# A change to a kernel

A Trainium2 kernel in raw Bass. Each change is traced through the code before it is run; then its result is given, and at the end why.

## The inputs

The reference program's inputs, by name, type and shape:

~~~text
x: float32 [128, 64, 128]
ctx_1024: float32 [128, 64, 128]
fside_1xSxS2_0: float32 [1, 64, 64]
g_xattn: float32 [2]
g_ffn: float32 [2]
L0_xattn_igate_kernel: float32 [384, 4]
L0_xattn_igate_bias: float32 [4]
L0_xattn_fgate_kernel: float32 [384, 4]
L0_xattn_fgate_bias: float32 [4]
L0_xattn_rms_scale: float32 [32]
L0_ffn_wg: float32 [128, 8]
L0_ffn_w1: float32 [8, 128, 512]
L0_ffn_b1: float32 [8, 512]
L0_ffn_w2: float32 [8, 512, 128]
L0_ffn_b2: float32 [8, 128]
L1_xattn_W1: float32 [128, 128]
L1_xattn_b1: float32 [128]
L1_xattn_W2: float32 [128, 128]
L1_xattn_b2: float32 [128]
L1_ffn_CB: float32 [128, 128]
L1_ffn_SCB: float32 [128]
L1_ffn_bias: float32 [128]
~~~

## The kernel

This version passes the check below. Parts that the changes do not touch are left out, as marked.

~~~python
from contextlib import ExitStack
import concourse.bass as bass
from concourse import mybir
F32 = mybir.dt.float32
BF16 = mybir.dt.bfloat16
I32 = mybir.dt.int32
ALU = mybir.AluOpType
ACT = mybir.ActivationFunctionType
AX = mybir.AxisListType.X
P = 128
GT = 4
GW = GT * P
LN_EPS = 1e-5
MASKED = -1e30
def nth(g, k, n):
    return g * n + k
def need(eng, sem, value):
    if isinstance(value, int) and value <= 0:
        return
    eng.wait_ge(sem, value)
def hold(eng, sem, value, go):
    if not isinstance(value, int):
        value = eng.to_reg(value)
        eng.wait_ge(go, 1)
    need(eng, sem, value)
def over_groups(eng, groups, stages, body):
    def step(half, parity, static):
        at = []
        for s in range(stages):
            back = s - parity
            h, q = (half, parity - s) if back <= 0 else (half - (back + 1) // 2, (parity - s) % 2)
            g = h * 2 + q
            at.append(None if static and not 0 <= g < groups else (g, h, q))
        body(at)
    first = (stages + 1) // 2
    for k in range(2 * first):
# ... lines 37 to 42 left out
class Norms:
    def __init__(self, name, sb, sem, go):
        self.go = go
        self.stats = sb(f"{name}_stats", [P, 2 * GT, 6])
        self.mv = sb(f"{name}_mv", [P, 2 * GT, 2])
        self.ve = sb(f"{name}_ve", [P, 2 * GT])
        self.log = sb(f"{name}_log", [P, 2 * GT])
        self.y0 = sb(f"{name}_y0", [P, 2 * GT])
        self.t = sb(f"{name}_t", [P, 2, 2 * GT])
        self.rstd = sb(f"{name}_rstd", [P, 2 * GT])
        self.stats_done = sem(f"{name}_stats_done")
        self.mv_done = sem(f"{name}_mv_done")
        self.ve_done = sem(f"{name}_ve_done")
        self.log_done = sem(f"{name}_log_done")
        self.y0_done = sem(f"{name}_y0_done")
        self.newton = sem(f"{name}_newton")
        self.applied = [sem(f"{name}_applied{i}") for i in range(2)]
    @staticmethod
    def span(parts):
        return slice(parts[0][0] * GT, (parts[-1][0] + 1) * GT)
    def dve_stats(self, dve, k, parts):
        for i, wait, tile in parts:
            wait()
            for t in range(GT):
                last = dve.bn_stats(self.stats[:, i * GT + t, :], tile(t))
        last.then_inc(self.stats_done, 1)
        hold(dve, self.stats_done, k + 1, self.go)
        for i, _, _ in parts:
            for t in range(GT):
                last = dve.bn_aggr(self.mv[:, i * GT + t, :], self.stats[:, i * GT + t, :])
        last.then_inc(self.mv_done, 1)
        c = self.span(parts)
        dve.wait_ge(self.mv_done, k + 1)
        dve.tensor_scalar(self.ve[:, c], self.mv[:, c, 1], LN_EPS, None, ALU.add).then_inc(self.ve_done, 1)
    def act_guess(self, act, k, parts):
        c = self.span(parts)
        act.wait_ge(self.ve_done, k + 1)
        act.activation(self.log[:, c], self.ve[:, c], ACT.Ln).then_inc(self.log_done, 1)
        act.wait_ge(self.log_done, k + 1)
        act.activation(self.y0[:, c], self.log[:, c], ACT.Exp, scale=-0.5).then_inc(self.y0_done, 1)
    def dve_newton(self, dve, k, parts):
        c = self.span(parts)
        dve.wait_ge(self.y0_done, k + 1)
        dve.tensor_tensor(self.t[:, 0, c], self.y0[:, c], self.y0[:, c], ALU.mult).then_inc(self.newton, 1)
        dve.wait_ge(self.newton, nth(k, 1, 3))
        dve.scalar_tensor_tensor(out=self.t[:, 1, c], in0=self.t[:, 0, c], scalar=-0.5, in1=self.ve[:, c],
                                 op0=ALU.mult, op1=ALU.mult).then_inc(self.newton, 1)
        dve.wait_ge(self.newton, nth(k, 2, 3))
        dve.scalar_tensor_tensor(out=self.rstd[:, c], in0=self.t[:, 1, c], scalar=1.5, in1=self.y0[:, c],
                                 op0=ALU.add, op1=ALU.mult).then_inc(self.newton, 1)
    def dve_apply(self, dve, k, i, out, tile):
        dve.wait_ge(self.newton, nth(k, 3, 3))
        for t in range(GT):
            j = i * GT + t
            last = dve.tensor_scalar(out(t), tile(t), self.mv[:, j, 0:1], self.rstd[:, j:j + 1],
                                     ALU.subtract, ALU.mult)
        last.then_inc(self.applied[i], 1)
def step_of(at):
    s = next(s for s, here in enumerate(at) if here)
    return at[s][0] + s
def flamingo(nc, x, ctx_1024, fside, g_xattn, g_ffn, igate_kernel, igate_bias, fgate_kernel, fgate_bias,
             rms_scale, wg, w1, b1, w2, b2, pw1, pb1, pw2, pb2, CB, SCB, cbias, out):
    NB, S, D = x.shape
    N = NB * S
    NH = igate_kernel.shape[1]
    HD = D // NH
    E = wg.shape[1]
    F = w1.shape[2]
    FC = F // P
    CAP = max((N + E - 1) // E, 4)
    NT = N // P
    NG = N // GW
    BG = GW // S
    R = GT * NH
    HA = HD + 1
    assert D == P and S == P // 2 and CAP == 2 * GW and E * CAP == N and R == 16 and NG == 2 * E
    ctx = ExitStack()
    with ctx:
        def sb(name, shape, dt=F32):
            return ctx.enter_context(nc.sbuf_tensor("s_" + name, shape, dt))
        def sem(name):
            return ctx.enter_context(nc.semaphore(name))
        m_dram = [nc.dram_tensor(f"m_scratch{i}", (2, R * S), F32, kind="Internal").ap() for i in range(2)]
        slots_x = nc.dram_tensor("slots_x", (2 * N, D), F32, kind="Internal").ap()
        slots_y = nc.dram_tensor("slots_y", (N, D), F32, kind="Internal").ap()
        ident = sb("ident", [P, P])
        tri = sb("tri", [P, P])
        tri_b = sb("tri_b", [P, P], BF16)
        ones_b = sb("ones_b", [P, P], BF16)
        cap = sb("cap", [P, S])
        prio = sb("prio", [P, E])
        prio_i = sb("prio_i", [P, E], I32)
        trash_i = sb("trash_i", [P, NT], I32)
        trash = sb("trash", [P, NT])
        carry = sb("carry", [P, 2, E])
        carry_i = sb("carry_i", [P, E], I32)
        reset = sb("reset", [R, P])
        kq = sb("kq", [P, 2 * NH])
        kk = sb("kk", [P, 2 * NH])
        kv = sb("kv", [P, 2 * NH])
        kc = sb("kc", [P, 2 * NH])
        gate_bias = sb("gate_bias", [P, 2 * NH])
# ... lines 145 to 174 left out
        xn1 = sb("xn1", [P, GT, D])
# ... lines 176 to 188 left out
        ex = sb("ex", [P, 2, R * S])
# ... lines 190 to 225 left out
        bank = [ctx.enter_context(nc.psum_tensor(f"bank{i}", [P, 512], F32)) for i in range(2)]
        heads = ctx.enter_context(nc.psum_tensor("heads", [P, 4, 512], F32))
        bank += [None] * 4 + [ctx.enter_context(nc.psum_tensor(f"bank{i}", [P, 512], F32)) for i in (6, 7)]
        par_in = sem("par_in")
        iotas = sem("iotas")
        consts = sem("consts")
# ... lines 232 to 238 left out
        xt1_done = sem("xt1_done")
# ... lines 240 to 257 left out
        l_done = sem("l_done")
        lcap_done = sem("lcap_done")
# ... lines 260 to 314 left out
        stored = [sem(f"stored{i}") for i in range(2)]
        ln12, ln34 = (Norms(name, sb, sem, consts) for name in ("ln12", "ln34"))
        x_rows = x.rearrange("b s d -> (b s) d").rearrange("(t p) d -> p t d", p=P)
        ctx_rows = ctx_1024.rearrange("b s d -> (b s) d").rearrange("(t p) d -> p t d", p=P)
        out_rows = out.rearrange("b s d -> (b s) d").rearrange("(t p) d -> p t d", p=P)
        slots_rows = slots_x.rearrange("(t p) d -> p t d", p=P)
        y_rows = slots_y.rearrange("(t p) d -> p t d", p=P)
        w1_rows = w1.rearrange("e m f -> m e f")
        w2_rows = w2.rearrange("e (c f) m -> f e c m", f=P)
        def tiles(g):
            return bass.ds(g * GT, GT)
        def xtile(g):
            return lambda t: xs[:, bass.ds(g * GW + t * P, P)]
        def xgroup(g):
            return xs[:, bass.ds(g * GW, GW)]
        def one_row(v):
            return v.rearrange("(a n) -> a n", a=1)
        CONSTS = 24
        block = ctx.enter_context(nc.Block())
        setup_loads = [
            (kq[:, 0:NH], igate_kernel[0:D, :]), (kq[:, NH:], fgate_kernel[0:D, :]),
            (kk[:, 0:NH], igate_kernel[D:2 * D, :]), (kk[:, NH:], fgate_kernel[D:2 * D, :]),
            (kv[:, 0:NH], igate_kernel[2 * D:, :]), (kv[:, NH:], fgate_kernel[2 * D:, :]),
            (gate_bias[:, 0:NH], one_row(igate_bias).to_broadcast([P, NH])),
            (gate_bias[:, NH:], one_row(fgate_bias).to_broadcast([P, NH])),
            (gx[:, :], one_row(g_xattn).to_broadcast([P, 2])),
            (gf[:, :], one_row(g_ffn).to_broadcast([P, 2])),
            (rmsb[:, :], one_row(rms_scale).to_broadcast([P, HD])),
            (wg_sb[:, :], wg), (pw1_sb[:, :], pw1), (pw2_sb[:, :], pw2), (cb_sb[:, :], CB),
            (rows[0:E * FC, :], b1.rearrange("e (c f) -> (e c) f", f=P)),
            (rows[32:33, :], one_row(pb1)), (rows[33:34, :], one_row(pb2)), (rows[34:35, :], one_row(SCB)),
            (cbias_b[:, :], one_row(cbias).to_broadcast([P, P])),
            (mask[0:S, :], fside[0]), (mask[S:P, :], fside[0]),
        ]
        PARAMS = 16 * len(setup_loads)
        FILL = 2 * GW
# ... lines 351 to 353 left out
        def _(sp):
            def load(g, half, q):
                if not isinstance(g, int) or g >= 2:
                    hold(sp, ct_done, g - 1, consts)
                    hold(sp, vaug_done, g - 1, consts)
                sp.dma_start(xgroup(g).rearrange("p (t d) -> p t d", t=GT), x_rows[:, tiles(g), :]).then_inc(x_in[q], 16)
                sp.dma_start(ctxb[:, q, :, :], ctx_rows[:, tiles(g), :]).then_inc(ctx_in[q], 16)
            def spread_max(g, half, q):
                hold(sp, mrow_done, g + 1, consts)
                sp.dma_start(m_dram[q].rearrange("b (r i) -> r b i", i=S),
                             mrow[:, q, :].rearrange("r (b i) -> r b i", b=2)).then_inc(m_out[q], 16)
                hold(sp, m_out[q], half * 16 + 16, consts)
                hold(sp, l_done, g - 1, consts)
                for b in range(2):
                    sp.dma_start(mb[b * S:(b + 1) * S, q, :],
                                 m_dram[q][b:b + 1, :].to_broadcast([S, R * S])).then_inc(m_in[q], 16)
            load(0, 0, 0)
            sp.wait_ge(consts, 2)
# ... lines 372 to 390 left out
            for e in range(E):
                sp.dma_start(b2b[:, e, :], one_row(b2[e]).to_broadcast([P, D])).then_inc(par_in, 16)
            def load_w(e, half, q):
                hold(sp, y_ps, e * 2 - 2, consts)
                sp.dma_start(w1_sb[:, q, :], w1_rows[:, e, :]).then_inc(w_in[q], 16)
                sp.dma_start(w2_sb[:, q, :, :], w2_rows[:, e, :, :]).then_inc(w_in[q], 16)
            def load_xe(s, half, q):
                hold(sp, xet_ps, s - 1, consts)
                sp.dma_start(xe[:, q, :, :], slots_rows[:, tiles(s), :]).then_inc(xe_in[q], 16)
            def store_y(s, half, q):
                hold(sp, y_done, s + 1, consts)
                sp.dma_start(y_rows[:, tiles(s), :], ye[:, q, :, :]).then_inc(y_out[q], 16)
# ... lines 403 to 421 left out
            def load_v(g, half, q):
                hold(sp, o3_ps, g - 1, consts)
                sp.dma_start(ctxv[:, q, :, 0:D], ctx_rows[:, tiles(g), :]).then_inc(v_in[q], 16)
                sp.dma_start(kpr[:, q, :], kpt[:, bass.ds(g * GW, GW)]).then_inc(kpr_in[q], 16)
            def store(g, half, q):
                hold(sp, xo_done, g + 1, consts)
                sp.dma_start(out_rows[:, tiles(g), :], xo[:, q, :, :]).then_inc(stored[q], 16)
# ... lines 429 to 439 left out
        def _(pool):
            done = 0
            def step(ins):
                nonlocal done
                done += 1
                ins.then_inc(consts, 1)
                pool.wait_ge(consts, done)
            step(pool.memset(zeros, 0.0))
            step(pool.memset(rows[:, :], 0.0))
            step(pool.memset(qbd, 0.0))
            step(pool.memset(ident[:, :], 0.0))
            step(pool.affine_select(out=ident[:, :], in_=ident[:, :], compare_op=ALU.not_equal, fill=1.0, base=0,
                                    pattern=[[-1, P]], channel_multiplier=1))
            step(pool.memset(tri[:, :], 1.0))
            step(pool.affine_select(out=tri[:, :], in_=tri[:, :], compare_op=ALU.is_ge, fill=0.0, base=0,
                                    pattern=[[1, P]], channel_multiplier=-1))
            step(pool.tensor_copy(tri_b[:, :], tri[:, :]))
            step(pool.memset(tri[0:S, S:P], 0.0))
            step(pool.memset(cap[:, :], 0.0))
            for b in range(2):
                half = cap[b * S:(b + 1) * S, :]
                step(pool.affine_select(out=half, in_=half, compare_op=ALU.is_ge, fill=MASKED, base=0,
                                        pattern=[[1, S]], channel_multiplier=-1))
            step(pool.memset(reset[:, :], 0.0))
            step(pool.memset(reset[:, :].rearrange("r (b i) -> r b i", b=2)[:, :, 0:1], -1e38))
            step(pool.memset(ones_b[:, :], 1.0))
            step(pool.memset(onehot[:, :, :], 0.0))
            step(pool.memset(vaug[:, :, :, :, HD:HA], 1.0))
            step(pool.memset(ctxv[:, :, :, D:D + 1], 1.0))
            step(pool.iota(prio_i[:, :], pattern=[[-1, E]], base=E, channel_multiplier=0))
            step(pool.iota(trash_i[:, :], pattern=[[P, NT]], base=N, channel_multiplier=1))
            step(pool.iota(carry_i[:, :], pattern=[[CAP, E]], base=-1, channel_multiplier=0))
            step(pool.tensor_copy(prio[:, :], prio_i[:, :]))
            step(pool.tensor_copy(trash[:, :], trash_i[:, :]))
            step(pool.tensor_copy(carry[:, 0, :], carry_i[:, :]))
            assert done == CONSTS
            def exponents(g, half, q):
                hold(pool, m_in[q], half * 32 + 32, consts)
                hold(pool, a_done, g + 1, consts)
                hold(pool, cw_done, nth(g - 1, 0, GT), consts)
                pool.tensor_tensor(ex[:, q, :].rearrange("p (r i) -> p r i", i=S),
                                   am[:, q, :].unsqueeze(2).to_broadcast([P, R, S]),
                                   mb[:, q, :].rearrange("p (r i) -> p r i", i=S),
                                   ALU.subtract).then_inc(l_done, 1)
            def add_heads(g, half, q):
                hold(pool, hs_done, g + 1, consts)
                pool.tensor_tensor(hs[:, q, :, :], hs[:, q, :, :],
                                   head_w[:, :].unsqueeze(1).to_broadcast([P, GT, D]), ALU.mult).then_inc(hsw_done, 1)
                hold(pool, hsw_done, g + 1, consts)
                pool.tensor_tensor(xgroup(g), xgroup(g), hs[:, q, :, :].rearrange("p t d -> p (t d)"),
                                   ALU.add).then_inc(x1_done, 1)
            def scatter(g, half, q):
                hold(pool, slot_done, g + 1, consts)
                if isinstance(g, int) and g == 0:
                    pool.wait_ge(filled, 16 * (NT * D // FILL))
                for t in range(GT):
                    pool.indirect_dma_start(out=slots_x, out_offset=bass.IndirectOffsetOnAxis(ap=sidx[:, q, t:t + 1], axis=0),
                                            in_=xn2[:, q, t, :], in_offset=None).then_inc(scattered[q], 16)
            def first_pass(at):
                _, two, three, _, five = at
                if five:
                    scatter(*five)
                if two:
                    exponents(*two)
                if three:
                    add_heads(*three)
# ... lines 506 to 518 left out
            def add_bias(g, half, q):
                hold(pool, x3_done, g + 1, consts)
                hold(pool, xo_done, g - 1, consts)
                pool.tensor_tensor(xb[:, q, :, :], xgroup(g).rearrange("p (t d) -> p t d", t=GT),
                                   fbias[:, :].unsqueeze(1).to_broadcast([P, GT, D]), ALU.add).then_inc(xb_done, 1)
            def last_pass(at):
                one, _, _, _, five = at
                if one:
                    gather(*one)
                if five:
                    add_bias(*five)
            over_groups(pool, NG, 5, last_pass)
        @block.scalar
        def _(act):
# ... lines 533 to 535 left out
            def keys(g, half, q):
                act.wait_ge(ct_done, g + 1)
                act.activation(kt[:, q, :], bank[1][:, :], ACT.Copy).then_inc(kt_done, 1)
            def projected_keys(g, half, q):
                hold(act, kp_done, g + 1, consts)
                act.activation(kpt[:, bass.ds(g * GW, GW)], bank[1][:, :], ACT.Identity,
                               bias=pc[:, 0:1]).then_inc(kpt_done, 1)
            def values(g, half, q):
                act.wait_ge(ctx_in[q], half * 16 + 16)
                need(act, pv_done, nth(g - 2, GT, GT))
                act.activation(vaug[:, q, :, :, 0:HD], ctxb[:, q, :, :].rearrange("p t (h d) -> p t h d", h=NH),
                               ACT.Copy).then_inc(vaug_done, 1)
            def queries(g, half, q):
                act.wait_ge(xt1_done, g + 1)
                act.activation(qt[:, :], bank[0][:, :], ACT.Copy).then_inc(qt_done, 1)
            def queries_by_head(g, half, q):
                for h in range(NH):
                    hp = slice(h * HD, (h + 1) * HD)
                    act.activation(qbd[hp, q, :].rearrange("p (b h i) -> p b h i", b=BG, h=NH)[:, :, h, :],
                                   bank[0][hp, :].rearrange("p (b i) -> p b i", b=BG), ACT.Copy).then_inc(qbd_done, 1)
            def soft_part(g, half, q):
                act.wait_ge(gate_steps, nth(g, 2, 3))
                act.activation(eneg[:, :], negabs[:, :], ACT.Exp).then_inc(gate_act, 1)
                act.wait_ge(gate_act, nth(g, 1, 2))
                act.activation(softp[:, :], eneg[:, :], ACT.Ln, bias=1.0).then_inc(gate_act, 1)
            def exp_m(g, half, q):
                act.wait_ge(mtok_done, g + 1)
                need(act, n_done, nth(g - 2, 1, 4))
                act.activation(em[:, q, :], mtok[:, :], ACT.Exp, scale=-1.0).then_inc(em_done, 1)
            def decays(g, half, q):
                act.wait_ge(lcap_done, g + 1)
                act.activation(ex[:, q, :], ex[:, q, :], ACT.Exp).then_inc(ex_done, 1)
            def squares(g, half, q):
                act.wait_ge(n_done, nth(g, 1, 4))
                act.activation(sq[:, :, :, :],
                               heads[:, :, NH * S:NH * (S + HA)].rearrange("p t (h d) -> p t h d", d=HA)[:, :, :, 0:HD],
                               ACT.Square).then_inc(sq_done, 1)
            def rms_guess(g, half, q):
                act.wait_ge(z_done, nth(g, 1, 4))
                act.activation(zz[:, 1, :], zz[:, 0, :], ACT.Ln).then_inc(z_act, 1)
                act.wait_ge(z_act, nth(g, 1, 2))
                act.activation(zz[:, 2, :], zz[:, 1, :], ACT.Exp, scale=-0.5).then_inc(z_act, 1)
            def routed_rows(g, half, q):
                act.wait_ge(xt2_ps, g + 1)
                act.activation(xt2[:, :], bank[7][:, :], ACT.Copy).then_inc(xt2_done, 1)
            def route_exp(g, half, q):
                act.wait_ge(route, nth(g, 2, 6))
                act.activation(rt[:, 1, :, :], rt[:, 0, :, :], ACT.Exp).then_inc(route_act, 1)
            def first_pass(at):
                one, two, three, four = at
                norms = [(i,) for i, here in enumerate((one, four)) if here]
                if norms:
                    ln12.act_guess(act, step_of(at), norms)
                if one:
                    keys(*one)
                if two:
                    exp_m(*two)
                    values(*two)
                if four:
                    routed_rows(*four)
                if one:
                    projected_keys(*one)
                if three:
                    squares(*three)
                    rms_guess(*three)
                if four:
                    route_exp(*four)
                if one:
# ... lines 604 to 611 left out
            def gelu(s, e):
                for c in range(FC):
                    hold(act, h_ps, nth(s, c + 1, FC), consts)
                    if c == 0:
                        hold(act, y_ps, s - 1, consts)
                    col = cols[:, bass.ds(e * FC + c, 1)]
                    act.activation(ht[:, s_par, c, :], heads[:, c, :], ACT.Gelu_apprx_tanh,
                                   bias=col).then_inc(h_done, 1)
            s_par = 0
            for s in range(2):
# ... lines 622 to 627 left out
            def queries3(g, half, q):
                act.wait_ge(q3_ps, g + 1)
                need(act, qp_ps, g)
                act.activation(qt3[:, :], bank[0][:, :], ACT.Copy).then_inc(q3_done, 1)
            def projected_queries(g, half, q):
                act.wait_ge(qp_ps, g + 1)
                act.activation(qp[:, q, :], bank[1][:, :], ACT.Identity, bias=pc[:, 0:1]).then_inc(qp_done, 1)
            def probabilities(g, half, q):
                act.wait_ge(sm_steps, nth(g, 3, 3))
                need(act, prt_ps, g)
                act.activation(pr[:, :, :], sm[:, 1, :, :], ACT.Exp).then_inc(pr_done, 1)
            def turned_probabilities(g, half, q):
                act.wait_ge(prt_ps, g + 1)
                need(act, o3_ps, g)
                act.activation(prt[:, :, :].rearrange("p u n -> p (u n)"), heads[:, 1, 0:2 * P], ACT.Copy).then_inc(prt_done, 1)
            def rows4(g, half, q):
                act.wait_ge(xt4_ps, g + 1)
                need(act, f_out_ps, g)
                act.activation(xt4[:, :], bank[6][:, :], ACT.Copy).then_inc(xt4_done, 1)
            def last_pass(at):
                one, two, three, four, five = at
                if four:
# ... lines 650 to 664 left out
        def _(pe):
            pe.wait_ge(consts, CONSTS)
            pe.wait_ge(par_in, PARAMS)
            pe.transpose(bank[0][:, 0:40], rows[0:40, :], ident[0:40, 0:40]).then_inc(pe_setup, 1)
# ... lines 669 to 674 left out
            def turn_context(g, half, q):
                pe.wait_ge(ctx_in[q], half * 16 + 16)
                need(pe, kpt_done, g)
                for t in range(GT):
                    last = pe.transpose(bank[1][:, t * P:(t + 1) * P], ctxb[:, q, t, :], ident[:, :])
                last.then_inc(ct_done, 1)
            def project_keys(g, half, q):
                pe.wait_ge(kt_done, g + 1)
                pe.matmul(bank[1][:, :], pa[:, :], kt[:, q, :], start=True, stop=True).then_inc(kp_done, 1)
            def turn_queries(g, half, q):
                pe.wait_ge(ln12.applied[0], g + 1)
                need(pe, qbd_done, NH * g)
                for t in range(GT):
                    last = pe.transpose(bank[0][:, t * P:(t + 1) * P], xn1[:, t, :], ident[:, :])
                last.then_inc(xt1_done, 1)
            def gate_products(g, half, q):
                pe.wait_ge(qt_done, g + 1)
                need(pe, mtok_done, g)
                for t in range(GT):
                    o = bank[6][:, t * 2 * NH:(t + 1) * 2 * NH]
                    pe.matmul(o, qt[:, t * P:(t + 1) * P], kq[:, :], start=True, stop=False)
                    last = pe.matmul(o, kt[:, q, t * P:(t + 1) * P], kc[:, :], start=False, stop=True)
                last.then_inc(gates_ps, 1)
            def forget_sums(g, half, q):
                pe.wait_ge(gate_steps, nth(g, 3, 3))
                pe.matmul(bank[6][:, 64:64 + R], tri[:, :], logf[:, :], start=True, stop=True).then_inc(f_ps, 1)
            def turn_a(g, half, q):
                pe.wait_ge(a_done, g + 1)
                pe.transpose(bank[6][0:R, 128:256], am[:, q, :], ident[:, :]).then_inc(at_ps, 1)
            def turn_maxima(g, half, q):
                hold(pe, mrow_done, g + 1, consts)
                pe.transpose(bank[6][:, 256:256 + R], mrow[:, q, :], ident[0:R, 0:R]).then_inc(mt_ps, 1)
            def scores(g, q, tiles_of):
                for t in tiles_of:
                    if t == 0:
                        pe.wait_ge(qbd_done, nth(g, NH, NH))
                        need(pe, hs_done, g)
                    for b in range(2 * t, 2 * t + 2):
                        last = pe.matmul(heads[(b % 2) * S:(b % 2 + 1) * S, t, 0:NH * S], kt[:, q, b * S:(b + 1) * S],
                                         qbd[:, q, b * NH * S:(b + 1) * NH * S], start=True, stop=True)
                    last.then_inc(scores_done, 1)
# ... lines 716 to 726 left out
            def turn_routed(g, half, q):
                pe.wait_ge(ln12.applied[1], g + 1)
                need(pe, cum_used, g)
                for t in range(GT):
                    last = pe.transpose(bank[7][:, t * P:(t + 1) * P], xn2[:, q, t, :], ident[:, :])
                last.then_inc(xt2_ps, 1)
            def logits(g, half, q):
                pe.wait_ge(xt2_done, g + 1)
                for t in range(GT):
                    last = pe.matmul(bank[7][:, t * E:(t + 1) * E], xt2[:, t * P:(t + 1) * P], wg_sb[:, :], start=True, stop=True)
                last.then_inc(logits_ps, 1)
            def count_tokens(g, half, q):
                pe.wait_ge(onehot_done, g + 1)
                W = (GT + 1) * E
# ... lines 741 to 746 left out
                last.then_inc(cum_ps, 1)
            def first_pass(at):
                one, two, three, four = at
                if three:
# ... lines 751 to 788 left out
            def down(s, q, wq):
                pe.wait_ge(h_done, nth(s, FC, FC))
                need(pe, y_done, s)
                for t in range(GT):
                    for c in range(FC):
                        last = pe.matmul(bank[6][:, t * D:(t + 1) * D], ht[:, q, c, t * P:(t + 1) * P], w2_sb[:, wq, c, :],
                                         start=(c == 0), stop=(c == FC - 1))
                last.then_inc(y_ps, 1)
            def expert_quad(quad, first=False):
                for j in range(4):
                    s = quad * 4 + j
                    if j % 2 == 0:
                        pe.wait_ge(w_in[j // 2], quad * 32 + 32)
                    turn_and_up(s, quad * 2 + j // 2, j % 2, j // 2)
                    if not (first and j == 0):
                        down(s - 1, (j - 1) % 2, ((j - 1) % 4) // 2)
# ... lines 805 to 810 left out
            def turn_queries3(g, half, q):
                pe.wait_ge(ln34.applied[0], g + 1)
                need(pe, q3_done, g)
                for t in range(GT):
                    last = pe.transpose(bank[0][:, t * P:(t + 1) * P], xn3[:, t, :], ident[:, :])
                last.then_inc(q3_ps, 1)
            def project_queries(g, half, q):
                pe.wait_ge(q3_done, g + 1)
                need(pe, qp_done, g)
                pe.matmul(bank[1][:, :], pa[:, :], qt3[:, :], start=True, stop=True).then_inc(qp_ps, 1)
# ... lines 821 to 829 left out
            def turn_probabilities(g, half, q):
                pe.wait_ge(pr_done, g + 1)
                need(pe, prt_done, g)
                for u in range(2):
                    last = pe.transpose(heads[:, 1, u * P:(u + 1) * P],
                                        pr[:, 2 * u:2 * u + 2, :].rearrange("p c k -> p (c k)"), ident[:, :])
                last.then_inc(prt_ps, 1)
# ... lines 837 to 847 left out
            def turn_rows4(g, half, q):
                pe.wait_ge(ln34.applied[1], g + 1)
                need(pe, xt4_done, g)
                for t in range(GT):
                    last = pe.transpose(bank[6][:, t * P:(t + 1) * P], xn4[:, t, :], ident[:, :])
                last.then_inc(xt4_ps, 1)
            def product4(g, half, q):
                pe.wait_ge(xt4_done, g + 1)
                need(pe, xo_done, g)
                for t in range(GT):
                    last = pe.matmul(bank[7][:, t * D:(t + 1) * D], xt4[:, t * P:(t + 1) * P], cbt[:, :], start=True, stop=True)
                last.then_inc(f_out_ps, 1)
            def last_pass(at):
                one, two, three, four, five = at
                if four:
                    turn_probabilities(*four)
# ... lines 864 to 876 left out
        def _(dve):
            dve.wait_ge(par_in, PARAMS)
            dve.tensor_tensor(kc[:, :], kk[:, :], kv[:, :], ALU.add).then_inc(dve_setup, 1)
            dve.wait_ge(act_setup, 2)
            dve.tensor_scalar(rmsw[:, :], rmsb[:, :], 1.0, tx[:, 0:1], ALU.add, ALU.mult).then_inc(dve_setup, 1)
            dve.wait_ge(dve_setup, 2)
            dve.tensor_copy(head_w[:, :].rearrange("p (h d) -> p h d", h=NH),
                            rmsw[:, :].unsqueeze(1).to_broadcast([P, NH, HD])).then_inc(dve_setup, 1)
            dve.tensor_scalar(fbias[:, :], cbias_b[:, :], tf[:, 1:2], None, ALU.mult).then_inc(dve_setup, 1)
            dve.wait_ge(pe_setup, 2)
            dve.tensor_copy(cols[:, :], bank[0][:, 0:40]).then_inc(dve_setup, 1)
            dve.tensor_copy(pw2t[:, :], bank[0][:, 128:256]).then_inc(dve_setup, 1)
            dve.wait_ge(dve_setup, 5)
            dve.tensor_scalar(scb_t[:, :], cols[:, SCBC:SCBC + 1], 1.0 / 127.0, tf[:, 1:2], ALU.mult, ALU.mult).then_inc(dve_setup, 1)
            dve.wait_ge(dve_setup, 7)
            dve.tensor_scalar(cbs[:, :], cb_sb[:, :], scb_t[:, 0:1], None, ALU.mult).then_inc(dve_setup, 1)
            dve.wait_ge(pe_setup, 5)
            dve.tensor_copy(pa[:, :], bank[0][:, 256:384]).then_inc(dve_setup, 1)
            dve.tensor_tensor(pc[:, :], bank[1][:, 0:1], cols[:, PB2:PB2 + 1], ALU.add).then_inc(dve_setup, 1)
            dve.tensor_copy(cbt[:, :], bank[1][:, 128:256]).then_inc(dve_setup, 1)
            def norm1(k, g, half, q):
                need(dve, xt1_done, g)
                ln12.dve_apply(dve, k, 0, lambda t: xn1[:, t, :], xtile(g))
            def gate_values(g, half, q):
                dve.wait_ge(gates_ps, g + 1)
                dve.tensor_tensor(gates[:, :, :].rearrange("p k (t h) -> p k t h", t=GT),
                                  bank[6][:, 0:2 * R].rearrange("p (t k h) -> p k t h", t=GT, k=2),
                                  gate_bias[:, :].rearrange("p (k h) -> p k h", k=2).unsqueeze(2).to_broadcast([P, 2, GT, NH]),
                                  ALU.add).then_inc(gate_steps, 1)
                dve.wait_ge(gate_steps, nth(g, 1, 3))
                dve.scalar_tensor_tensor(out=negabs[:, :], in0=gates[:, 1, :], scalar=-1.0, in1=gates[:, 1, :],
                                         op0=ALU.mult, op1=ALU.min).then_inc(gate_steps, 1)
            def log_forget(g, half, q):
                dve.wait_ge(gate_act, nth(g, 2, 2))
                dve.scalar_tensor_tensor(out=logf[:, :], in0=gates[:, 1, :], scalar=0.0, in1=softp[:, :],
                                         op0=ALU.min, op1=ALU.subtract).then_inc(gate_steps, 1)
            def a_values(g, half, q):
                dve.wait_ge(f_ps, g + 1)
                dve.tensor_copy(fcum[:, :], bank[6][:, 64:64 + R]).then_inc(gate_copy, 1)
                dve.wait_ge(gate_copy, g + 1)
                need(dve, l_done, g - 1)
                dve.tensor_tensor(am[:, q, :], gates[:, 0, :], fcum[:, :], ALU.subtract).then_inc(a_done, 1)
            def running_max(g, half, q):
                dve.wait_ge(at_ps, g + 1)
                if not isinstance(g, int) or g >= 2:
                    dve.wait_ge(m_out[q], half * 16)
                dve.tensor_tensor_scan(mrow[:, q, :], reset[:, :], bank[6][0:R, 128:256], 0.0, ALU.add, ALU.max).then_inc(mrow_done, 1)
            def max_by_token(g, half, q):
                dve.wait_ge(mt_ps, g + 1)
                dve.tensor_tensor(mtok[:, :], bank[6][:, 256:256 + R], fcum[:, :], ALU.add).then_inc(mtok_done, 1)
            def cap_exponents(g, half, q):
                dve.wait_ge(l_done, g + 1)
                e3 = ex[:, q, :].rearrange("p (r i) -> p r i", i=S)
                dve.tensor_tensor(e3, e3, cap[:, :].unsqueeze(1).to_broadcast([P, R, S]), ALU.min).then_inc(lcap_done, 1)
            def decayed_scores(g, q, tiles_of):
                for t in tiles_of:
                    if t == 0:
                        dve.wait_ge(ex_done, g + 1)
                    dve.wait_ge(scores_done, nth(g, t + 1, GT))
                    need(dve, pv_done, nth(g - 1, t + 1, GT))
                    dve.scalar_tensor_tensor(out=cw[:, t, :, :].rearrange("p h i -> p (h i)"), in0=heads[:, t, 0:NH * S],
                                             scalar=float(HD) ** -0.5, in1=ex[:, q, t * NH * S:(t + 1) * NH * S],
                                             op0=ALU.mult, op1=ALU.mult).then_inc(cw_done, 1)
            def normalisers(g, half, q):
                dve.wait_ge(pv_done, nth(g, GT, GT))
                dve.wait_ge(em_done, g + 1)
                o4 = heads[:, :, NH * S:NH * (S + HA)].rearrange("p t (h d) -> p t h d", d=HA)
                dve.tensor_tensor(nn[:, 0, :].rearrange("p (t h) -> p t h", t=GT), o4[:, :, :, HD],
                                  em[:, q, :].rearrange("p (t h) -> p t h", t=GT), ALU.max).then_inc(n_done, 1)
                dve.wait_ge(n_done, nth(g, 1, 4))
                dve.tensor_scalar(nn[:, 1, :], nn[:, 0, :], 1e-6, None, ALU.add).then_inc(n_done, 1)
                dve.wait_ge(n_done, nth(g, 2, 4))
                dve.scalar_tensor_tensor(out=nn[:, 2, :], in0=nn[:, 1, :], scalar=1e-6, in1=nn[:, 1, :],
                                         op0=ALU.mult, op1=ALU.mult).then_inc(n_done, 1)
            def mean_squares(g, half, q):
                dve.wait_ge(sq_done, g + 1)
                dve.tensor_reduce(ss[:, :].rearrange("p (t h) -> p t h", t=GT), sq[:, :, :, :], AX, ALU.add).then_inc(n_done, 1)
                dve.wait_ge(n_done, nth(g, 4, 4))
                dve.scalar_tensor_tensor(out=zz[:, 0, :], in0=ss[:, :], scalar=1.0 / HD, in1=nn[:, 2, :],
                                         op0=ALU.mult, op1=ALU.add).then_inc(z_done, 1)
            def rms_newton(g, step):
                if step == 1:
                    dve.wait_ge(z_act, nth(g, 2, 2))
                    dve.tensor_tensor(zz[:, 3, :], zz[:, 2, :], zz[:, 2, :], ALU.mult).then_inc(z_done, 1)
                    return
                dve.wait_ge(z_done, nth(g, step, 4))
                if step == 2:
                    dve.scalar_tensor_tensor(out=zz[:, 4, :], in0=zz[:, 3, :], scalar=-0.5, in1=zz[:, 0, :],
                                             op0=ALU.mult, op1=ALU.mult).then_inc(z_done, 1)
                else:
                    dve.scalar_tensor_tensor(out=zz[:, 5, :], in0=zz[:, 4, :], scalar=1.5, in1=zz[:, 2, :],
                                             op0=ALU.add, op1=ALU.mult).then_inc(z_done, 1)
            def scaled_heads(g, half, q):
                dve.wait_ge(z_done, nth(g, 4, 4))
                need(dve, x1_done, g - 1)
                for t in range(GT):
                    last = dve.tensor_tensor(hs[:, q, t, :].rearrange("p (h d) -> p h d", h=NH),
                                             heads[:, t, NH * S:NH * (S + HA)].rearrange("p (h d) -> p h d", d=HA)[:, :, 0:HD],
                                             zz[:, 5, t * NH:(t + 1) * NH].unsqueeze(2).to_broadcast([P, NH, HD]), ALU.mult)
                last.then_inc(hs_done, 1)
            def norm2(k, g, half, q):
                if not isinstance(g, int) or g >= 2:
                    dve.wait_ge(scattered[q], half * (16 * GT))
                ln12.dve_apply(dve, k, 1, lambda t: xn2[:, q, t, :], xtile(g))
            def choose(g, step):
# ... lines 982 to 987 left out
                if step == 2:
                    dve.tensor_tensor(rt[:, 0, :, :], lg, rs[:, 8, :].unsqueeze(2).to_broadcast([P, GT, E]), ALU.subtract).then_inc(route, 1)
                elif step == 3:
                    dve.scalar_tensor_tensor(out=rt[:, 2, :, :], in0=rt[:, 0, :, :], scalar=0.0,
                                             in1=prio[:, :].unsqueeze(1).to_broadcast([P, GT, E]),
                                             op0=ALU.is_ge, op1=ALU.mult).then_inc(route, 1)
                elif step == 4:
                    dve.tensor_reduce(rs[:, 1, :], rt[:, 2, :, :], AX, ALU.max).then_inc(route, 1)
                else:
                    dve.tensor_tensor(onehot[:, 0:GT, :], rt[:, 2, :, :],
                                      rs[:, 1, :].unsqueeze(2).to_broadcast([P, GT, E]), ALU.is_equal).then_inc(onehot_done, 1)
                    dve.tensor_scalar(rs[:, 3, :], rs[:, 1, :], -float(CAP), float((E + 1) * CAP), ALU.mult, ALU.add).then_inc(limit_done, 1)
            def count(g, half, q):
                dve.wait_ge(cum_ps, g + 1)
                cum = bank[7][:, 128:128 + (GT + 1) * E].rearrange("p (t e) -> p t e", e=E)
                dve.tensor_tensor(rt[:, 3, :, :], cum[:, 0:GT, :], carry[:, q:q + 1, :].to_broadcast([P, GT, E]), ALU.add).then_inc(slot_steps, 1)
                dve.tensor_tensor(carry[:, 1 - q, :], cum[:, GT, :], carry[:, q, :], ALU.add).then_inc(cum_used, 1)
            def place(g, half, q):
                dve.wait_ge(route_act, g + 1)
                dve.tensor_reduce(rs[:, 9, :], rt[:, 1, :, :], AX, ALU.add).then_inc(route, 1)
                dve.wait_ge(slot_steps, nth(g, 1, 6))
                dve.tensor_tensor(rt[:, 4, :, :], rt[:, 3, :, :], onehot[:, 0:GT, :], ALU.mult).then_inc(slot_steps, 1)
                dve.wait_ge(route, nth(g, 5, 6))
                dve.reciprocal(rs[:, 2, :], rs[:, 9, :]).then_inc(route, 1)
                dve.wait_ge(slot_steps, nth(g, 2, 6))
                slot, limit, beyond = rs[:, 0, :], rs[:, 3, :], rs[:, 7, :]
                dve.tensor_reduce(slot, rt[:, 4, :, :], AX, ALU.add).then_inc(slot_steps, 1)
                dve.wait_ge(slot_steps, nth(g, 3, 6))
                dve.wait_ge(limit_done, g + 1)
                dve.tensor_tensor(beyond, slot, limit, ALU.subtract).then_inc(slot_steps, 1)
                dve.tensor_tensor(rs[:, 5, :], slot, trash[:, tiles(g)], ALU.subtract).then_inc(slot_steps, 1)
                dve.wait_ge(slot_steps, nth(g, 5, 6))
                dve.scalar_tensor_tensor(out=rs[:, 6, :], in0=beyond, scalar=0.0, in1=rs[:, 5, :],
                                         op0=ALU.is_lt, op1=ALU.mult).then_inc(slot_steps, 1)
                dve.scalar_tensor_tensor(out=gidx[:, tiles(g)], in0=beyond, scalar=-1.0, in1=limit,
                                         op0=ALU.min, op1=ALU.add).then_inc(read_done, 1)
                dve.wait_ge(route, nth(g, 6, 6))
                dve.scalar_tensor_tensor(out=gw[:, tiles(g)], in0=beyond, scalar=0.0, in1=rs[:, 2, :],
                                         op0=ALU.is_lt, op1=ALU.mult).then_inc(read_done, 1)
                dve.wait_ge(slot_steps, nth(g, 6, 6))
                dve.tensor_tensor(sidx[:, q, :], rs[:, 6, :], trash[:, tiles(g)], ALU.add).then_inc(slot_done, 1)
            def first_pass(at):
                one, two, three, four = at
                if two:
                    log_forget(*two)
                norms = []
                if one:
                    norms.append((0, lambda: hold(dve, x_in[one[2]], one[1] * 16 + 16, consts), xtile(one[0])))
                if four:
                    norms.append((1, lambda: hold(dve, x1_done, four[0] + 1, consts), xtile(four[0])))
                if norms:
                    ln12.dve_stats(dve, step_of(at), norms)
                if three:
                    decayed_scores(three[0], three[2], (0, 1))
                if two:
                    a_values(*two)
                if three:
                    decayed_scores(three[0], three[2], (2, 3))
                if norms:
                    ln12.dve_newton(dve, step_of(at), norms)
                if two:
                    running_max(*two)
                if four:
                    norm2(step_of(at), *four)
                if two:
                    max_by_token(*two)
                if one:
                    norm1(step_of(at), *one)
                if three:
                    normalisers(*three)
                    mean_squares(*three)
                if four:
                    choose(four[0], 1)
                    choose(four[0], 2)
                    choose(four[0], 3)
                if three:
                    rms_newton(three[0], 1)
                if four:
                    choose(four[0], 4)
                if three:
                    rms_newton(three[0], 2)
                if four:
                    choose(four[0], 5)
                if three:
                    rms_newton(three[0], 3)
                    scaled_heads(*three)
                if four:
                    count(*four)
                if two:
                    cap_exponents(*two)
                if four:
                    place(*four)
                if one:
                    gate_values(*one)
            gate_copy = sem("gate_copy")
            slot_steps = sem("slot_steps")
            limit_done = sem("limit_done")
            dve.wait_ge(consts, CONSTS)
            over_groups(dve, NG, 4, first_pass)
            dve.wait_ge(par_in, PARAMS + 16 * E)
            def evac_x(s):
                dve.wait_ge(xet_ps, s + 1)
                need(dve, h_ps, nth(s - 1, FC, FC))
                dve.tensor_copy(xet[:, :], bank[0][:, :]).then_inc(xet_done, 1)
            def evac_y(s, q, e):
                dve.wait_ge(y_ps, s + 1)
                if not isinstance(s, int) or s >= 2:
                    dve.wait_ge(y_out[q], e * 16)
                dve.tensor_tensor(ye[:, q, :, :], bank[6][:, :].rearrange("p (t d) -> p t d", t=GT),
                                  b2b[:, bass.ds(e, 1), :].to_broadcast([P, GT, D]), ALU.add).then_inc(y_done, 1)
            evac_x(0)
            evac_x(1)
# ... lines 1100 to 1111 left out
            dve.wait_ge(read_done, 2 * NG)
            dve.tensor_scalar(gwt[:, :], gw[:, :], tf[:, 0:1], None, ALU.mult).then_inc(gwt_done, 1)
            dve.wait_ge(gwt_done, 1)
            def add_experts(g, half, q):
                dve.wait_ge(yg_in[q], half * (16 * GT) + 16 * GT)
                for t in range(GT):
                    last = dve.scalar_tensor_tensor(out=xtile(g)(t), in0=yg[:, q, t, :], scalar=gwt[:, bass.ds(g * GT + t, 1)],
                                                    in1=xtile(g)(t), op0=ALU.mult, op1=ALU.add)
                last.then_inc(x2_done, 1)
            def exponents3(g, half, q):
                dve.wait_ge(s3_ps, g + 1)
                dve.scalar_tensor_tensor(out=sm[:, 0, :, :], in0=heads[:, 0, 0:GT * S].rearrange("p (c k) -> p c k", k=S),
                                         scalar=float(D) ** -0.5, in1=mask[:, :].unsqueeze(1).to_broadcast([P, GT, S]),
                                         op0=ALU.mult, op1=ALU.add).then_inc(sm_steps, 1)
                dve.wait_ge(sm_steps, nth(g, 1, 3))
                dve.tensor_reduce(smx[:, :], sm[:, 0, :, :], AX, ALU.max).then_inc(sm_steps, 1)
                dve.wait_ge(sm_steps, nth(g, 2, 3))
                need(dve, pr_done, g)
                dve.tensor_tensor(sm[:, 1, :, :], sm[:, 0, :, :], smx[:, :].unsqueeze(2).to_broadcast([P, GT, S]),
                                  ALU.subtract).then_inc(sm_steps, 1)
            def attention_sums(g, half, q):
                dve.wait_ge(o3_ps, g + 1)
                dve.reciprocal(rsum[:, 0, :].rearrange("p (b t) -> p b t", b=2), o3[:, :, :, D]).then_inc(o3_steps, 1)
                dve.wait_ge(o3_steps, nth(g, 1, 2))
                dve.tensor_scalar(rsum[:, 1, :], rsum[:, 0, :], tx[:, 1:2], None, ALU.mult).then_inc(o3_steps, 1)
            def add_attention(g, half, q):
                dve.wait_ge(o3_steps, nth(g, 2, 2))
                for t in range(GT):
                    last = dve.scalar_tensor_tensor(out=xtile(g)(t), in0=o3[:, t // 2, t % 2, 0:D], scalar=rsum[:, 1, t:t + 1],
                                                    in1=xtile(g)(t), op0=ALU.mult, op1=ALU.add)
                last.then_inc(x3_done, 1)
            def outputs(g, half, q):
                dve.wait_ge(f_out_ps, g + 1)
                dve.wait_ge(xb_done, g + 1)
                if not isinstance(g, int) or g >= 2:
                    dve.wait_ge(stored[q], half * 16)
                dve.tensor_tensor(xo[:, q, :, :], bank[7][:, :].rearrange("p (t d) -> p t d", t=GT), xb[:, q, :, :],
                                  ALU.add).then_inc(xo_done, 1)
            def last_pass(at):
                one, two, three, four, five = at
                norms = []
# ... lines 1153 to 1177 left out
_INS = ['x', 'ctx_1024', 'fside_1xSxS2_0', 'g_xattn', 'g_ffn', 'L0_xattn_igate_kernel', 'L0_xattn_igate_bias',
# ... lines 1179 to 1181 left out
_OUTS = [((128, 64, 128), 'float32')]
def kernel(**inputs):
# ... lines 1184 to 1189 left out
    for name in _INS:
        a = _np.ascontiguousarray(inputs[name])
        arrays[f"in_{name}_dram"] = a
        args.append(nc.dram_tensor(f"in_{name}_dram", a.shape, _mybir.dt.from_np(a.dtype), kind="ExternalInput").ap())
    for i, (shape, dtype) in enumerate(_OUTS):
        dt = _mybir.dt.from_np(_np.dtype(dtype))
        args.append(nc.dram_tensor(f"out_{i}_dram", shape, dt, kind="ExternalOutput").ap())
# ... lines 1197 to 1200 left out
~~~

## The check

Each version is built for the chip and then run in the instruction-level simulator with its race detector on. The run must end, and the outputs must be finite and agree with the reference within bounds. A version can fail by a data race, a semaphore race, a deadlock, NaN or inf, wrong values, a read of memory that it has not written, or a refusal by the build. The simulator fills memory that was never written with NaN and refuses most reads of bytes that still belong to an earlier tile. The race detector takes semaphore waits and drains, with what follows from them, as order. Queue order serves between TensorE's matmuls and transposes, except in the row-tile case below; on another engine it does not order a compute instruction's write after an earlier compute instruction's read, whatever the distance. It also counts as data races, when nothing orders them, two engines on one PSUM bank and 32-partition quadrant, reads included; two matmuls from different row tiles of one tiling mode into one bank and quadrant; and two Pool instructions in which different Q7 cores both read or both write the same 16 partitions, the cores being counted from each operand's start partition. A wait on an engine's compute instruction covers its earlier compute instructions. Most reads of SBUF or PSUM bytes last written under another tensor's name are refused, padding included.

## Change 1, to the kernel above

~~~diff
--- before.py
+++ after.py
@@ -56,6 +56,8 @@
         self.log_done = sem(f"{name}_log_done")
         self.y0_done = sem(f"{name}_y0_done")
         self.newton = sem(f"{name}_newton")
+        self.shift = sb(f"{name}_shift", [P, GT])
+        self.shift_done = sem(f"{name}_shift_done")
         self.applied = [sem(f"{name}_applied{i}") for i in range(2)]
     @staticmethod
     def span(parts):
@@ -90,6 +92,15 @@
         dve.wait_ge(self.newton, nth(k, 2, 3))
         dve.scalar_tensor_tensor(out=self.rstd[:, c], in0=self.t[:, 1, c], scalar=1.5, in1=self.y0[:, c],
                                  op0=ALU.add, op1=ALU.mult).then_inc(self.newton, 1)
+    def dve_shift(self, dve, k, g):
+        dve.wait_ge(self.newton, nth(k, 3, 3))
+        dve.scalar_tensor_tensor(out=self.shift[:, :], in0=self.mv[:, 0:GT, 0], scalar=-1.0, in1=self.rstd[:, 0:GT],
+                                 op0=ALU.mult, op1=ALU.mult).then_inc(self.shift_done, 1)
+    def act_apply(self, act, g, out, tile):
+        act.wait_ge(self.shift_done, g + 1)
+        for t in range(GT):
+            last = act.activation(out(t), tile(t), ACT.Identity, bias=self.shift[:, t:t + 1], scale=self.rstd[:, t:t + 1])
+        last.then_inc(self.applied[0], 1)
     def dve_apply(self, dve, k, i, out, tile):
         dve.wait_ge(self.newton, nth(k, 3, 3))
         for t in range(GT):
@@ -129,7 +140,6 @@
         tri = sb("tri", [P, P])
         tri_b = sb("tri_b", [P, P], BF16)
         ones_b = sb("ones_b", [P, P], BF16)
-        cap = sb("cap", [P, S])
         prio = sb("prio", [P, E])
         prio_i = sb("prio_i", [P, E], I32)
         trash_i = sb("trash_i", [P, NT], I32)
@@ -329,7 +339,7 @@
             return xs[:, bass.ds(g * GW, GW)]
         def one_row(v):
             return v.rearrange("(a n) -> a n", a=1)
-        CONSTS = 24
+        CONSTS = 21
         block = ctx.enter_context(nc.Block())
         setup_loads = [
             (kq[:, 0:NH], igate_kernel[0:D, :]), (kq[:, NH:], fgate_kernel[0:D, :]),
@@ -455,11 +465,6 @@
                                     pattern=[[1, P]], channel_multiplier=-1))
             step(pool.tensor_copy(tri_b[:, :], tri[:, :]))
             step(pool.memset(tri[0:S, S:P], 0.0))
-            step(pool.memset(cap[:, :], 0.0))
-            for b in range(2):
-                half = cap[b * S:(b + 1) * S, :]
-                step(pool.affine_select(out=half, in_=half, compare_op=ALU.is_ge, fill=MASKED, base=0,
-                                        pattern=[[1, S]], channel_multiplier=-1))
             step(pool.memset(reset[:, :], 0.0))
             step(pool.memset(reset[:, :].rearrange("r (b i) -> r b i", b=2)[:, :, 0:1], -1e38))
             step(pool.memset(ones_b[:, :], 1.0))
@@ -481,6 +486,12 @@
                                    am[:, q, :].unsqueeze(2).to_broadcast([P, R, S]),
                                    mb[:, q, :].rearrange("p (r i) -> p r i", i=S),
                                    ALU.subtract).then_inc(l_done, 1)
+                hold(pool, l_done, g + 1, consts)
+                for b in range(2):
+                    half_ex = ex[b * S:(b + 1) * S, q, :]
+                    pool.affine_select(out=half_ex, in_=half_ex, compare_op=ALU.is_ge, fill=MASKED, base=0,
+                                       pattern=[[0, R], [1, S]], channel_multiplier=-1).then_inc(lcap_done, 1)
+                hold(pool, lcap_done, nth(g, 2, 2), consts)
             def add_heads(g, half, q):
                 hold(pool, hs_done, g + 1, consts)
                 pool.tensor_tensor(hs[:, q, :, :], hs[:, q, :, :],
@@ -548,6 +559,9 @@
             def queries(g, half, q):
                 act.wait_ge(xt1_done, g + 1)
                 act.activation(qt[:, :], bank[0][:, :], ACT.Copy).then_inc(qt_done, 1)
+            def norm1(g, half, q):
+                need(act, xt1_done, g)
+                ln12.act_apply(act, g, lambda t: xn1[:, t, :], xtile(g))
             def queries_by_head(g, half, q):
                 for h in range(NH):
                     hp = slice(h * HD, (h + 1) * HD)
@@ -563,7 +577,7 @@
                 need(act, n_done, nth(g - 2, 1, 4))
                 act.activation(em[:, q, :], mtok[:, :], ACT.Exp, scale=-1.0).then_inc(em_done, 1)
             def decays(g, half, q):
-                act.wait_ge(lcap_done, g + 1)
+                act.wait_ge(lcap_done, nth(g, 2, 2))
                 act.activation(ex[:, q, :], ex[:, q, :], ACT.Exp).then_inc(ex_done, 1)
             def squares(g, half, q):
                 act.wait_ge(n_done, nth(g, 1, 4))
@@ -588,6 +602,7 @@
                     ln12.act_guess(act, step_of(at), norms)
                 if one:
                     keys(*one)
+                    norm1(*one)
                 if two:
                     exp_m(*two)
                     values(*two)
@@ -894,9 +909,6 @@
             dve.tensor_copy(pa[:, :], bank[0][:, 256:384]).then_inc(dve_setup, 1)
             dve.tensor_tensor(pc[:, :], bank[1][:, 0:1], cols[:, PB2:PB2 + 1], ALU.add).then_inc(dve_setup, 1)
             dve.tensor_copy(cbt[:, :], bank[1][:, 128:256]).then_inc(dve_setup, 1)
-            def norm1(k, g, half, q):
-                need(dve, xt1_done, g)
-                ln12.dve_apply(dve, k, 0, lambda t: xn1[:, t, :], xtile(g))
             def gate_values(g, half, q):
                 dve.wait_ge(gates_ps, g + 1)
                 dve.tensor_tensor(gates[:, :, :].rearrange("p k (t h) -> p k t h", t=GT),
@@ -924,10 +936,6 @@
             def max_by_token(g, half, q):
                 dve.wait_ge(mt_ps, g + 1)
                 dve.tensor_tensor(mtok[:, :], bank[6][:, 256:256 + R], fcum[:, :], ALU.add).then_inc(mtok_done, 1)
-            def cap_exponents(g, half, q):
-                dve.wait_ge(l_done, g + 1)
-                e3 = ex[:, q, :].rearrange("p (r i) -> p r i", i=S)
-                dve.tensor_tensor(e3, e3, cap[:, :].unsqueeze(1).to_broadcast([P, R, S]), ALU.min).then_inc(lcap_done, 1)
             def decayed_scores(g, q, tiles_of):
                 for t in tiles_of:
                     if t == 0:
@@ -1045,14 +1053,15 @@
                     decayed_scores(three[0], three[2], (2, 3))
                 if norms:
                     ln12.dve_newton(dve, step_of(at), norms)
+                if one:
+                    need(dve, ln12.applied[0], one[0])
+                    ln12.dve_shift(dve, step_of(at), one[0])
                 if two:
                     running_max(*two)
                 if four:
                     norm2(step_of(at), *four)
                 if two:
                     max_by_token(*two)
-                if one:
-                    norm1(step_of(at), *one)
                 if three:
                     normalisers(*three)
                     mean_squares(*three)
@@ -1073,8 +1082,6 @@
                     scaled_heads(*three)
                 if four:
                     count(*four)
-                if two:
-                    cap_exponents(*two)
                 if four:
                     place(*four)
                 if one:
~~~

### Trace

1. Hunks in order.
- Norms: new `shift` [P, GT] in SBUF and semaphore `shift_done`, for both ln12 and ln34.
- New `dve_shift` reads `mv[:, 0:GT, 0]` and `rstd[:, 0:GT]` and writes `shift`. New `act_apply` reads the tiles, `shift` and `rstd`, and increments `applied[0]`.
- `cap` and its three Pool setup steps go; CONSTS 24 becomes 21.
- Pool `exponents` gains a wait on `l_done`, two `affine_select` over `ex[:, q, :]` halves that increment `lcap_done`, and a wait on it.
- ACT gains `norm1` after `keys`; `decays` waits for `nth(g, 2, 2)`.
- DVE loses `norm1` and `cap_exponents`; it gains `need(dve, ln12.applied[0], one[0])` and `dve_shift` after `dve_newton`.

2. Constants. One memset and two `affine_select` steps leave, so 24 − 3 = 21, and `assert done == CONSTS` agrees. The printed early wait `sp.wait_ge(consts, 2)` refers to steps before the removed ones. The start of the scalar block is left out. SBUF loses 256 B per partition and gains two 16-byte tensors. Two semaphores are added; the total cannot be formed.

3. Is dropping the zero cap a value change? Before: min(ex, cap), with cap 0 where i ≥ p and −1e30 elsewhere. Now the value where i − p ≥ 0 stays `am − mb`. `mb` is the running maximum from `tensor_tensor_scan(... ALU.add, ALU.max)` with `reset` −1e38 at i = 0 of each half and 0 elsewhere. So m[i] ≥ a[p] for every i ≥ p of the same batch, and the difference is at most 0 there. Where i < p the fill −1e30 replaces the value, and Exp gives 0 as before.

4. Affine pattern. `half_ex` is [64, 1024]; `[[0, R], [1, S]]` is 16 × 64 = 1024 elements, with r outermost, matching `"p (r i)"`. For b = 1 the base is 0 at start partition 64, the channel convention the removed `cap` halves used. The operands are SBUF only, so the Pool PSUM prohibition does not bite. Whether the builder accepts a two-level pattern on a flat free axis of equal count is not shown; the counts match.

5. Pool core ordering. The subtraction covers 128 partitions, so partitions 64–79 belong to core 4; the b = 1 select counts cores from partition 64, so core 0 handles them. The Trainium skill's GPSIMD page says consecutive Pool instructions are no barrier between cores. `hold(pool, l_done, g + 1, consts)` stands between, and covers earlier Pool work such as the preceding `add_heads`. The two selects touch partitions 0–63 and 64–127, disjoint. Afterwards `hold(pool, lcap_done, nth(g, 2, 2), consts)` stands before `add_heads`, whose core mapping differs again. Values: g = 0 waits for 2, g = 7 for 16, g = 15 for 32. No later increment can come before the earlier wait passes.

6. `ex` across engines. ACT `decays` waits for 2g + 2, both selects. The Pool's first write to `ex[q]` for g waits for `cw_done` ≥ 4(g − 1), which is every DVE read of group g − 2, and those followed `ex_done`. `am` and `mb` reuse still counts one `l_done` per group: DVE and SP wait for g − 1. This one holds.

7. What went with DVE's `l_done` wait? `a_values(g)` reads `gates[:, 0, :]` and `gate_values(g + 1)` overwrites it in the same step; DVE queue order does not order a write after a read. `running_max` waits for `at_ps` ≥ g + 1, and PE `turn_a` waits for `a_done` ≥ g + 1, so the read is finished. `fcum` is read last by `max_by_token`; `gate_products` needs `mtok_done` g and `gate_values` waits for `gates_ps`, before the next `fcum` write. `hs` and `sidx` have their own `x1_done` and `scattered` waits.

8. What did ACT get from DVE's old `lcap_done`? It covered earlier DVE reads. ACT's later writes carry waits of their own: `zz` by `z_done`, `sq` by `n_done`, `rt[:, 1]` by `route`, `em` by `n_done` nth(g − 2, 1, 4), `softp` by `gate_steps`. `mtok` is rewritten by DVE after `decayed_scores(three)` waited for `ex_done`, an ACT instruction of the earlier step that follows `exp_m` there: the printed part of ACT's first_pass has `exp_m` and no `decays`, whose call falls in the left-out tail.

9. Norm data. `dve_shift` waits for `newton` 3k + 3, so `mv` and `rstd` are ready; k equals g when `one` is present. Can the next `dve_newton` overwrite `rstd[:, 0:GT]` while ACT still reads it? It waits for `y0_done` k + 2, an ACT compute instruction after the earlier step's `norm1`; a wait on it covers the engine's earlier compute instructions. `shift` is rewritten only after `applied[0]` ≥ g, which is ACT's read for g − 1. Does `bn_aggr` of the next step overwrite `mv` during `dve_shift`'s read? `gate_values(one)` ends the step waiting for `gates_ps` ≥ g + 1, reached through `shift_done`, `applied[0]`, `xt1_done`, `qt_done`. That closes it.

10. `xn1` and `xs`. ACT writes `xn1` after `need(act, xt1_done, g)`, and PE reads it after `applied[0]` ≥ g + 1. ACT's read of `xs` follows the load, because DVE's `x_in` wait precedes `shift_done`. Pool's `add_heads(g)` writes `xgroup(g)` after `hs_done` g + 1, long after DVE passed `gates_ps` for g.

11. PE's old cover through a DVE `applied[0]` included `max_by_token`. `gate_products` names `mtok_done` itself, `turn_queries` names `qbd_done`, and `scores` names `hs_done`. The setup reads of banks 0 and 1 by DVE still precede `shift_done`.

12. Deadlock. ACT now blocks on `shift_done` before `exp_m(two)`. DVE issues `dve_shift` after `a_values` and `dve_newton` but before `running_max` and `max_by_token`. ACT's next wait, `mtok_done`, already required all that DVE work, so no new cycle arises. In step 0 only `one` exists: stats, `act_guess`, newton, shift, norm1. In step 1 DVE's `applied[0]` ≥ 1 was implied by step 0's `gates_ps`. In the draining steps `one` is absent and none of it runs. PE's full order is partly left out, but its waits are unchanged.

13. Operand rules. `activation` with Identity takes [P, 1] scale and bias pointers; the Trainium skill's ScalarE page allows both per partition. x·rstd − mean·rstd equals (x − mean)·rstd up to fp32 rounding. `scalar_tensor_tensor` takes two SBUF inputs that both start at partition 0.

14. Weighing: no fault was met. The riskiest new access is ACT's read of `rstd` against the next newton write, closed by `dve.wait_ge(self.y0_done, k + 1)`; next comes the in-place select, closed by the `l_done` and `lcap_done` holds. The remaining doubt is the builder's treatment of the pattern and the lines left out. The version is expected to pass.

Verdict before the run: it passes the check (chance of passing: 84 in 100).

### Result

The version failed with a data race.

~~~text
RaceCondition: Serialization hazard (Pool instruction with Q7 core 4 reading SBUF partitions 64-79 then Pool instruction with Q7 core 0 reading SBUF partitions 64-79): the earlier instruction completes at semaphore $158 >= 64 and engine Pool has only waited for $158 >= 0 when the current instruction issues; two Q7 cores both reading, or both writing, the same 16 SBUF partitions at the same time can corrupt data and hang the Pool engine (seen on trn2 hardware). Make the Pool engine wait for the earlier instruction's completion before it issues the current one.
Earlier instruction:
I-508 :  PL DMACopy out=[dt.float32@slots_x_set:[[128, 16384], [1, 128]]] in=[dt.float32@s_xn2_set+384:[[1024, 128], [1, 128]], dt.int32@s_sidx_set+3:[[8, 128], [1, 1]], R[Pool_last_index_506]] queue=qPoolDynamic mode=Copy oob_is_err=True cce_op=AluOpType.bypass single_packet=False ant_dge_precooked=False  update:S[scattered0]+=16
Current instruction:
I-517 :  PL TensorScalarAffineSelect out=[dt.float32@s_ex_set+132096:[[2048, 64], [1, 1024]]] in=[R[Pool_val_-246811958_518], dt.float32@s_ex_set+132096:[[2048, 64], [1, 1024]]] base=0 pattern=[[0, 16], [1, 64]] channel_multiplier=-1 compare_op=AluOpType.is_ge fill_value=nan  update:S[lcap_done]++1
~~~

## Trying a fix

The message pairs scatter's last DMA with an `affine_select`. Offsets 384 and 3 give t = 3, q = 0; scattered0 reaches 4 × 16 = 64 for g = 0. Offset 132096 = 64 × 2048 + 1024 is `half_ex` for b = 1, q = 1, so `first_pass` runs `scatter(0)` and then `exponents(3)`. The DMA counts cores from partition 0, putting 64-79 on core 4; the select added by the change starts at 64, putting them on core 0. Its `l_done` hold covers the subtraction but no DMA completion, and Pool has waited for `scattered[q]` >= 0 only. Pool needs the full count, 64 × (half + 1), before the select. At the end of `scatter` the group's own half and q are at hand. `add_heads` and `add_bias` start at partition 0 and need no such wait.

~~~diff
--- before.py
+++ after.py
@@ -507,4 +507,5 @@
                     pool.indirect_dma_start(out=slots_x, out_offset=bass.IndirectOffsetOnAxis(ap=sidx[:, q, t:t + 1], axis=0),
                                             in_=xn2[:, q, t, :], in_offset=None).then_inc(scattered[q], 16)
+                hold(pool, scattered[q], half * (16 * GT) + 16 * GT, consts)
             def first_pass(at):
                 _, two, three, _, five = at
~~~

Each step that has both calls now finishes its four scatter DMAs before the select; the other parity was waited for one step earlier. The next increments of `scattered[q]` are issued after the wait, so the count cannot race, and the DMAs depend on nothing Pool issues later, so no cycle forms. One more register value per scatter in the loop, and a fault hidden behind this stop, are the remaining risks. A pass is likely. Chance of passing: 84 in 100.

The patched version passed the check.

The run bears out that Pool lacked a wait on the scatter's completion; the patched version was not run on a chip. The patch cures the fault with more order than needed: the wait also holds back the subtraction, and it stands in the draining steps for groups 13 to 15, where no select follows. It gives up the overlap of each scatter with Pool's later work. A wait for the same count directly before the b = 1 select should do, though that placement was not run.

## Why change 1 failed

The rule is in the check: two Pool instructions in which different Q7 cores both read, or both write, the same 16 partitions need the first one's completion ordered before the second, with cores counted from each operand's start partition. `m_in`, `a_done`, `cw_done` and `l_done` do not supply it. Before the change, the Pool compute printed in that loop spanned all 128 partitions from 0, so its cores matched the scatter's, and the half-selects over `cap` ran inside `step`, before any scatter.

The hazard is real on trn2. For this pair harm is unclear: that core 4 reads for an indirect DMA rests on the message, while the Trainium skill's DMA page has cores 0–1 compute the descriptors.

The trace in hindsight. Step 5 went wrong: `hold(pool, l_done, g + 1, consts)` "stands between, and covers earlier Pool work such as the preceding `add_heads`". It rightly found which core the b = 1 select uses, and the wait does order that select after the subtraction and earlier compute. It assumed that compute was the only earlier Pool work.

The printed `first_pass` puts `scatter(*five)` directly before `exponents(*two)`, and in the failing version no printed Pool wait names `scattered`. Step 7 mentioned `scattered` only as DVE's guard for `sidx`.

Step 14 named the two holds as closing the select; they do not cover the DMA. The trace named no second fault, and the run of the patched version met none.

To carry over. When a change adds or moves a Pool instruction, compare the start partitions of its operands with those of the earlier Pool instructions that may still be in flight, DMAs included. Where different cores would both read, or both write, the same 16 partitions, look for a wait that shows the earlier one complete, directly or through another engine's wait. A wait on a compute instruction's semaphore does not by itself show that a DMA has completed.
